# A change to a kernel

A Trainium2 kernel in raw Bass. Each change is traced through the code before it is run; then its result is given, and at the end why.

## The inputs

The reference program's inputs, by name, type and shape:

~~~text
x: float32 [8, 128, 64, 64]
L0_conv_w_theta: float32 [64, 128]
L0_conv_w_phi: float32 [64, 128]
L0_conv_w_g: float32 [64, 128]
L0_conv_w_last: float32 [128, 64]
L1_conv_conv_w: float32 [64, 128, 3, 3]
L1_conv_bn1_g: float32 [64]
L1_conv_bn1_b: float32 [64]
L1_conv_bn1_m: float32 [64]
L1_conv_bn1_v: float32 [64]
L1_conv_cg1_w: float32 [4, 64, 1, 1]
L1_conv_cg1_b: float32 [4]
L1_conv_cgbn_g: float32 [4]
L1_conv_cgbn_b: float32 [4]
L1_conv_cgbn_m: float32 [4]
L1_conv_cgbn_v: float32 [4]
L1_conv_cg2_w: float32 [64, 4, 1, 1]
L1_conv_cg2_b: float32 [64]
L1_conv_tau: float32 [8, 1, 1]
L2_conv_w: float32 [128, 128, 3, 3]
L2_conv_b_conv: float32 [128]
L2_conv_bias: float32 [128]
L2_conv_up_filter: float32 [12]
L2_conv_down_filter: float32 [12]
L3_conv_qkv_w: float32 [384, 128]
L3_conv_o1_w: float32 [128, 128]
L3_conv_o2_w: float32 [128, 128]
L3_conv_kln_w: float32 [8, 1, 16]
L3_conv_kln_b: float32 [8, 1, 16]
L3_conv_vln_w: float32 [8, 1, 16]
L3_conv_vln_b: float32 [8, 1, 16]
~~~

## The kernel

This version passes the check below. Parts that the changes do not touch are left out, as marked.

~~~python
import concourse.bass as bass
from concourse import mybir
from contextlib import ExitStack
import numpy as np
B, C, H, W = 8, 128, 64, 64
N = H * W
CB = 64
BW = 512
ROW_STEP = 28
LEAD = 6
PAD_STEPS = (5, 8, 11, 14, 17, 20, 25)
ZW = C + 2
NB = N // BW
MC = N // 128
Z_STEPS, SCALE_STEPS, BACK_STEP, ADD_STEP = (5, 9), (7, 11), 13, 15
NS, NPH, NPL = 3, 6, 4
DIRECT = (MC // 2 - 1, MC - 1)
ADDS = MC - 3
TAPS = 9
MID = 4
# ... lines 21 to 28 stand in the diff
HU = 2 * HC + 6
HK = HU // 2
NR = HU - 128
WR = (128 - 12) // 2 + 1
RC = 12
# ... lines 34 to 44 stand in the diff
TG = 7
NT, ND = -(-H // TG), -(-CR // TG)
GS = 13
SETUP = 12
# ... lines 49 to 54 stand in the diff
    return ap.unsqueeze(dim).broadcast_to(shape)
def build(nc, T, out):
    f32, f32r = mybir.dt.float32, mybir.dt.float32r
    ALU, ACT, AX = mybir.AluOpType, mybir.ActivationFunctionType, mybir.AxisListType
    ctx = ExitStack()
    with ctx:
# ... lines 61 to 66 left out
        X = sb("X", [C, N])
        Xi = X[:, :].rearrange("p (h w) -> p h w", h=H)
        ident = sb("ident", [128, 128])
# ... lines 70 to 72 left out
        w1s = sb("w1s", [C, TAPS, 2 * CB], f32r)
# ... lines 74 to 79 left out
        hdft, wdft, iwdft, ihdft = sb("hdft", [128, 2 * KH]), sb("wdft", [128, 128]), sb("iwdft", [128, 128]), sb("ihdft", [128, W])
# ... lines 81 to 83 left out
        b3, upm, dnm = sb("b3", [C, 3]), sb("upm", [HC, HU]), sb("dnm", [HK, 2, DW])
        upH, upL = sb("upH", [128, HU], f32r), sb("upL", [128, HU], f32r)
        upf = sb("upf", [C, 12])
        dnw = sb("dnw", [128, W])
        dnr = sb("dnr", [RC * NR, RC, W - WR])
        wkvc, wkm = sb("wkvc", [C, 2 * C]), sb("wkm", [C, 2 * HEADS])
# ... lines 90 to 95 left out
        def place(name, at, shape, dt=f32):
            size = -(-int(np.prod(shape[1:])) * 4 // 64) * 64
            assert at + size <= ARENA, name
            return nc.alloc_sbuf_tensor_at(name, shape, dt, offset=arena_at + at), at + size
        ThH, at = place("ThH", 0, [128, N], f32r)
        PhS, at = place("PhS", at, [128, N], f32r)
        ThL, at = place("ThL", at, [CB + 2, N], f32r)
        PhA, at = place("PhA", at, [CB + 2, N], f32r)
        gA, at = place("gA", at, [128, MC, 2 * CB + 1], f32r)
        PH, at = place("PH", at, [128, NPH, BW], f32r)
        PL, at = place("PL", at, [128, NPL, BW], f32r)
        sumA, at = place("sumA", at, [128, 2, BW])
        sumB, at = place("sumB", at, [128, BW])
        YH, at = place("YH", at, [128, BW])
        YL, at = place("YL", at, [128, BW])
        rec, at = place("rec", at, [128, 4])
        Zs, at = place("Zs", at, [128, 4, C])
        mx8, at = place("mx8", at, [128, 2, 4, NB])
        mxHL, at = place("mxHL", at, [128, 4, 2])
# ... lines 115 to 122 stand in the diff
        F1, at = place("F1", at, [128, CR, H])
        T1, at = place("T1", at, [128, KH, CR])
        FF, at = place("FF", at, [128, KH, CB])
        FFh, at = place("FFh", at, [128, 2, CB])
        SG, at = place("SG", at, [128, KH, CB])
        RG, at = place("RG", at, [128, KH * H])
# ... lines 129 to 134 stand in the diff
        XhL, at = place("XhL", at, [HC, HC, C], f32r)
        Xc, ax = place("Xc", at, [128, HC * HC])
        Z, at = place("Z", at, [HK, 2, W, C])
        XrH, ax = place("XrH", ax, [128, C, NR], f32r)
        XrL, ax = place("XrL", ax, [128, C, NR], f32r)
# ... lines 140 to 152 stand in the diff
        rs3, at = place("rs3", at, [128, 4, 32])
        uu, at = place("uu", pads_at, [128, 2, BW])
        tt, at = place("tt", at, [128, 2, BW])
        oo, at = place("oo", at, [128, 2, BW])
        w1, at = place("w1", 0, [C, TAPS, CB])
        w3, at = place("w3", at, [C, TAPS, C])
        wkv, at = place("wkv", at, [C, 2 * C])
        bank = [ctx.enter_context(nc.psum_tensor(f"bank{i}", [128, BW], f32)) for i in range(8)]
        psT = (bank[2], bank[3], bank[6], bank[7])
# ... lines 162 to 173 left out
        xr_padded, xg_padded = sem("xr_padded"), sem("xg_padded")
        mx_step, rec_ready, gh_done = sem("mx_step"), sem("rec_ready"), sem("gh_done")
        names = """setup zero1 p1H_done p1L_done c1_ready c1_moved c1_summed f_done tr_ready tr_act tr_dve
            gram_ready gram_step ffh_done ht_ready ht_act ht_dve wt_ready wt_act r_ready r_done sg_ready sg_done cg_used
            of_ready sq_done sqs_ready root_done xa_done il_ready il_act il_dve ik_ready abs_done xb_done
# ... lines 179 to 192 left out
        def plain(engine):
            engine.nop(nofuse=True)
# ... lines 195 to 200 left out
        def _(sp):
            for dst, name in weights:
                sp.dma_start(dst[tuple([slice(None)] * len(T[name].shape))], T[name]).then_inc(w_in, 16)
            for k in range(NB):
                sp.dma_start(X[:, k * BW:(k + 1) * BW], x_v[0, :, k * BW:(k + 1) * BW]).then_inc(x_in[k], 16)
            def finish(b, more):
                for k in range(NB):
# ... lines 208 to 210 left out
                    if more:
                        sp.wait_ge(t_done, b * NB + (k + 1) + START)
                        sp.dma_start(X[:, ck], x_v[b + 1, :, ck]).then_inc(x_in[k], 16)
# ... lines 214 to 236 left out
        def _(pe):
            def keep_warm(to, n):
                for _ in range(n):
                    pe.matmul(to[:, :], w3H[:, 0, :], w3H[:, 0:4, :], start=True, stop=True)
# ... lines 241 to 308 left out
            def one(b, j, par):
                g = b * NB + j
                for i in range(MC):
                    T = j * MC + i
# ... lines 313 to 327 left out
                    if not is_last(j):
                        to, s = ahead(T + LEAD)
# ... lines 330 to 340 left out
            def conv1(b):
                for r in range(NB):
# ... lines 343 to 353 left out
                    for t in range(TAPS):
                        ky, kx = divmod(t, 3)
# ... lines 356 to 360 left out
            def spectra(b):
# ... lines 362 to 401 left out
                for k in range(KH):
                    half = FFh[:, k // 32, :] if k % 32 == 0 else FF[:, k, :]
                    last = pe.matmul(bank[4][0:CB, 0:CB], FF[:, k, :], half, start=k == 0, stop=k == KH - 1)
                last.then_inc(gram_ready, 1)
            def channel_attention(b):
                pe.wait_ge(gram_step, b * GS + 13)
                for r in range(NB):
                    if r >= 2:
                        pe.wait_ge(sq_done, b * NB + (r - 1))
                    pe.matmul(bank[2 + r % 2][:, :], att[:, :], Fc[:, r * BW:(r + 1) * BW], start=True, stop=True).then_inc(of_ready, 1)
# ... lines 412 to 419 left out
            def gates(b):
                pe.wait_ge(cg_used, (b + 1) * 5)
                for q in range(16):
# ... lines 423 to 427 left out
                    if q == 6:
                        pe.wait_ge(gram_step, b * GS + 5)
                        plain(pe)
                        pe.matmul(bank[4][0:CB, CB:2 * CB], gram[:, :], dmat[:, :], start=True, stop=True).then_inc(gram_step, 1)
                    if q == 12:
                        pe.wait_ge(gram_step, b * GS + 11)
                        plain(pe)
                        pe.matmul(bank[4][0:CB, 2 * CB:3 * CB], aexp[:, :], ident[0:CB, 0:CB], start=True, stop=True).then_inc(gram_step, 1)
            def inverse(b):
                pe.wait_ge(il_act, (b + 1) * 8)
                pe.wait_ge(il_dve, (b + 1) * 8)
                for q in range(8):
                    if q >= 2:
                        pe.wait_ge(abs_done, b * 8 + (q - 1))
                    for s in range(8):
# ... lines 443 to 482 stand in the diff
                def down(g):
                    pe.wait_ge(ry_done, b * NRG + (g + 1))
                    if g >= 2:
                        pe.wait_ge(zr_done, b * NRG + (g - 1))
                    n, k = chans(g) * (W - WR), chans(g) * NR
                    for h in range(2):
# ... lines 489 to 502 stand in the diff
                    pe.wait_ge(s1_done, G - 1 + START)
                    for c in range(2):
                        ps = bank[s][0:HC, c * HU:(c + 1) * HU]
                        pe.matmul(ps, XgH[:, s, c, :], upH[:, :], start=True, stop=False)
                        pe.matmul(ps, XgH[:, s, c, :], upL[:, :], start=False, stop=False)
                        last = pe.matmul(ps, XgL[:, s, c, :], upH[:, :], start=False, stop=True)
                    last.then_inc(s1_ready, 1)
                def up_columns(G, s):
                    pe.wait_ge(s1_done, G + 1 + START)
                    pe.wait_ge(y_done, G - 1 + START)
                    ps = bank[2 + 2 * s][:, 0:2 * HU]
                    pe.matmul(ps, upH[:, 0:128], S1H[:, s, :], start=True, stop=False)
                    pe.matmul(ps, upH[:, 0:128], S1L[:, s, :], start=False, stop=False)
                    pe.matmul(ps, upL[:, 0:128], S1H[:, s, :], start=False, stop=True).then_inc(s2_ready, 1)
                def down_columns(G, s):
                    pe.wait_ge(y_done, G + 1 + START)
                    pe.wait_ge(z_done, G - 1 + START)
                    for c in range(2):
                        for h in range(2):
                            last = pe.matmul(bank[6 + s][0:HK, (c * 2 + h) * W:(c * 2 + h + 1) * W],
                                             Yt[:, s, c * HU + h * HK:c * HU + (h + 1) * HK], dnw[:, :], start=True, stop=True)
                    last.then_inc(s3_ready, 1)
# ... lines 525 to 530 stand in the diff
                        G = b * NGR + j * 2 + s
                        up_rows(G + 2, s)
                        up_columns(G + 1, 1 - s)
                        down_columns(G, s)
                up_columns(G0 + (NGR - 1), 1)
                down_columns(G0 + (NGR - 2), 0)
                down_columns(G0 + (NGR - 1), 1)
            def down_rows(b, p):
                if p == 0:
                    keep_warm(bank[2], 4)
                    pe.wait_ge(z_done, (b + 1) * NGR + START)
                if p == 7:
                    pe.wait_ge(z_added, b + 1)
                if p >= 2:
                    pe.wait_ge((s4_act, s4_dve)[p % 2], b * 4 + p // 2)
# ... lines 546 to 561 stand in the diff
                    for s in range(2):
                        for h in range(2):
                            last = pe.matmul(bank[4 + h][0:CH + 1, 0:CH + 1], kvn[:, q % 2, 4 * s + 2 * h, :], kvn[:, q % 2, 4 * s + 2 * h + 1, :],
# ... lines 565 to 568 left out
                for q in range(NG3 + 3):
# ... lines 570 to 575 left out
                    if q >= NG3 - 1:
                        keep_warm(bank[1], 2)
                keep_warm(bank[2], 2)
# ... lines 579 to 582 left out
                keep_warm(bank[2], 2)
# ... lines 584 to 592 left out
                keep_warm(bank[2], 2)
                pe.wait_ge(mi_done, b + 1)
                pe.matmul(bank[0][:, C:2 * C], MI[:, :], o1t[:, :], start=True, stop=True).then_inc(gt_ready, 1)
            def mlp(b):
# ... lines 597 to 601 left out
                keep_warm(bank[2], 2)
                pe.wait_ge(gt_done, b + 1)
                for k in range(NB):
                    if k >= 2:
                        pe.wait_ge(u_done, b * NB + (k - 1))
                    pe.matmul(bank[k % 2][:, :], GTm[:, :], X[:, k * BW:(k + 1) * BW], start=True, stop=True).then_inc(u_ready, 1)
# ... lines 608 to 610 left out
            def layers(b):
                conv1(b)
                spectra(b)
                gates(b)
# ... lines 615 to 622 stand in the diff
            pe.wait_ge(w_in, 16 * len(weights))
            pe.wait_ge(consts, 1)
            pe.wait_ge(setup, SETUP)
            with pe.Fori(0, B) as b:
# ... lines 627 to 629 left out
                plain(pe)
                keep_warm(bank[0], 6)
# ... lines 632 to 641 left out
                keep_warm(psYL, 4)
# ... lines 643 to 645 left out
        def _(act):
            def prep(b):
                for k in range(NB):
                    ck = slice(k * BW, (k + 1) * BW)
                    act.wait_ge(th_ready, b * NB + (k + 1))
                    act.activation(ThH[:, ck], bank[k % 2][:, :], ACT.Copy).then_inc(thH_done, 1)
                    act.wait_ge(ph_ready, b * NB + (k + 1))
                    act.activation(PhS[:, ck], bank[(2, 5)[k % 2]][:, :], ACT.Copy).then_inc(phH_done, 1)
                    act.wait_ge(g_ready, b * NB + (k + 1))
                    act.activation(gA[:, 4 * k:4 * k + 4, 1:CB + 1], bank[6 + k % 2][:, 0:4 * CB].rearrange("p (s k) -> p s k", s=4), ACT.Copy).then_inc(gh_done, 1)
            def row(g, blk):
                act.wait_ge(row_ready, g + 1)
                act.activation(ThL[CB:CB + 2, blk], psZ[CB:CB + 2, :], ACT.Copy).then_inc(row_written, 1)
            def padded1(b, k):
                act.wait_ge(zero1, b + 1)
                act.wait_ge(x1_done, b * NB + (k + 1) + START)
                act.activation(PH1[:, DIL + 8 * k:DIL + 8 * k + 8, DIL:DIL + W], Xi[:, 8 * k:8 * k + 8, :], ACT.Copy).then_inc(p1H_done, 1)
            def save_high(g, j):
# ... lines 664 to 666 left out
                act.activation(YH[:, :], psYH[:, :], ACT.Copy).then_inc(yH_saved, 1)
            def one(b, j, par):
                g = b * NB + j
                for i in range(MC):
                    T = j * MC + i
# ... lines 672 to 682 left out
                    act.activation(PH[:, T % NPH, :], psS[T % NS][:, :], ACT.Copy).then_inc(ph_done, 1)
# ... lines 684 to 687 left out
            def layer1(b):
                def feature(r):
                    act.wait_ge(c1_summed, b * NB + (r + 1))
                    act.activation(Fc[0:CB, r * BW:(r + 1) * BW], c1s[:, r % 2, :], ACT.Gelu, bias=bn1b[:, :], scale=bn1s[:, :]).then_inc(f_done, 1)
                for r in range(NB):
                    act.wait_ge(c1_ready, b * NB + (r + 1))
                    act.activation(c1t[:, r % 2, :], bank[r % 2][CB:128, :], ACT.Copy).then_inc(c1_moved, 1)
# ... lines 695 to 700 left out
                for q in range(0, NT, 2):
                    h0, h1 = TG * q, min(TG * q + TG, H)
                    act.wait_ge(tr_ready, b * NT + (q + 1))
                    act.activation(F1[0:W, :, h0:h1], bank[2 + q % 2][0:W, 0:(h1 - h0) * CR].rearrange("p (h c) -> p c h", c=CR), ACT.Copy).then_inc(tr_act, 1)
# ... lines 705 to 710 left out
                for q in range(5):
                    k0, k1 = 8 * q, min(8 * q + 8, KH)
                    act.wait_ge(r_ready, b * 5 + (q + 1))
                    act.activation(RG[0:MID, k0 * H:k1 * H], bank[2 + q % 2][0:MID, 0:(k1 - k0) * H], ACT.Gelu, bias=cgb[:, :], scale=cgs[:, :]).then_inc(r_done, 1)
                for q in range(5):
                    k0, k1 = 8 * q, min(8 * q + 8, KH)
                    act.wait_ge(wt_ready, b * 5 + (q + 1))
                    act.activation(FF[:, k0:k1, :], bank[q % 2][:, 0:(k1 - k0) * CB].rearrange("p (k c) -> p k c", c=CB), ACT.Copy).then_inc(wt_act, 1)
# ... lines 719 to 724 left out
                for q in range(0, 16, 2):
# ... lines 726 to 729 left out
                    if q == 0:
                        act.wait_ge(gram_step, b * GS + 2)
                        act.activation(den[:, 0:1], gdiag[:, 0:1], ACT.Sqrt, scale=2.0, bias=eps6[0:CB, :]).then_inc(gram_step, 1)
                    if q == 8:
                        act.wait_ge(gram_step, b * GS + 8)
                        act.activation(aexp[:, :], alog[:, :], ACT.Exp, bias=amax[:, 0:1], accum_out=asum[:, 0:1]).then_inc(gram_step, 1)
# ... lines 736 to 748 left out
                def padded2(q):
                    act.wait_ge(xb_done, b * 8 + (q + 1))
                    act.activation(PH2[:, 2 + 8 * q:10 + 8 * q, 2:2 + W], Xi[:, 8 * q:8 * q + 8, :], ACT.Copy).then_inc(p2H_done, 1)
                act.wait_ge(zero2, b + 1)
                act.wait_ge(xa_done, (b + 1) * 8)
                for q in range(8):
                    act.wait_ge(ik_ready, b * 8 + (q + 1))
                    if q >= 2:
                        act.wait_ge(xb_done, b * 8 + (q - 1))
                    act.activation(absv[CB:128, q % 2, :], bank[2 + q % 2][CB:128, :], ACT.Abs).then_inc(abs_done, 1)
                    if q >= 1:
# ... lines 760 to 779 stand in the diff
                def relus(G, s):
                    act.wait_ge(s2_ready, G + 1)
                    act.wait_ge(y_done, G - 1 + START)
                    act.activation(Rl[:, s, :], bank[2 + 2 * s][:, 0:2 * HU], ACT.Relu, scale=0.8 * GAIN).then_inc(relu_done, 1)
# ... lines 784 to 794 left out
            def layer3(b):
                def deviations(q):
                    act.wait_ge(ss_done, b * NG3 + (q + 1))
# ... lines 798 to 805 stand in the diff
                        resampled(q // 2 + 2)
                    act.wait_ge(tok_ready, b * NG3 + (q + 1))
                    if q >= 2:
                        act.wait_ge(ss_done, b * NG3 + (q - 1))
                    act.activation(sq3[:, q % 2, :], psT[q % 4][:, :], ACT.Square).then_inc(sq3_done, 1)
# ... lines 811 to 827 left out
            act.activation(bn1s[:, :], bn[:, 3:4], ACT.Sqrt, bias=eps5[0:CB, :]).then_inc(setup, 1)
            act.activation(cgs[:, :], cgp[:, 4:5], ACT.Sqrt, bias=eps5[0:MID, :]).then_inc(setup, 1)
# ... lines 830 to 838 left out
        def _(v):
            def prep(b):
                for k in range(NB):
# ... lines 842 to 846 left out
                    v.tensor_tensor(ThL[0:CB, ck], bank[k % 2][0:CB, :], ThH[0:CB, ck].bitcast(f32), ALU.subtract).then_inc(thL_done, 1)
# ... lines 848 to 851 left out
                    v.tensor_tensor(PhS[CB:128, ck], bank[(2, 5)[k % 2]][CB:128, :], PhS[CB:128, ck].bitcast(f32), ALU.subtract).then_inc(phL_done, 1)
                    v.wait_ge(gh_done, b * NB + (k + 1))
                    v.tensor_tensor(gA[:, 4 * k:4 * k + 4, CB + 1:2 * CB + 1], bank[6 + k % 2][:, 0:4 * CB].rearrange("p (s k) -> p s k", s=4),
                                    gA[:, 4 * k:4 * k + 4, 1:CB + 1].bitcast(f32), ALU.subtract).then_inc(g_done, 1)
                for s in range(MC - 4, MC):
                    maximum(b, 0, s)
            def maximum(b, j, s):
                k, t = divmod(s, 4)
                v.wait_ge(a_ready, b * (2 * NB * MC) + (2 * (j * MC + s + 1) + START))
                v.reduce_max(mx8[:, j % 2, t, k:k + 1], psA[s % 2][:, :], AX.X).then_inc(a_used, 1)
            def maxima(b, j):
                v.wait_ge(a_used, b * (NB * MC) + (j + 1) * MC)
                v.reduce_max(psZ[:, 0:4], mx8[:, j % 2, :, :], AX.X)
                v.reduce_max(mxHL[:, :, 0].bitcast(f32r), mx8[:, j % 2, :, :], AX.X).then_inc(mx_step, 1)
                v.wait_ge(mx_step, b * NB + (j + 1))
                v.tensor_tensor(mxHL[:, :, 1], psZ[:, 0:4], mxHL[:, :, 0], ALU.subtract).then_inc(mx_ready, 1)
            def padded1(b, k):
                v.wait_ge(p1H_done, b * NB + (k + 1))
                r = slice(DIL + 8 * k, DIL + 8 * k + 8)
                v.tensor_tensor(PL1[:, r, DIL:DIL + W], Xi[:, 8 * k:8 * k + 8, :], PH1[:, r, DIL:DIL + W].bitcast(f32), ALU.subtract).then_inc(p1L_done, 1)
            def scaled(b, j, half):
                v.wait_ge(z_ready, b * (2 * NB) + (2 * j + half + 1))
# ... lines 874 to 877 left out
            def add(b, j):
# ... lines 879 to 883 left out
            def one(b, j, par):
                for i in range(MC):
                    T = j * MC + i
# ... lines 887 to 892 left out
                    to, s = ahead(T + LEAD - 1)
# ... lines 894 to 905 left out
            def layer1(b):
# ... lines 907 to 918 left out
                for q in range(1, NT, 2):
                    h0, h1 = TG * q, min(TG * q + TG, H)
                    v.wait_ge(tr_ready, b * NT + (q + 1))
                    v.tensor_copy(F1[0:W, :, h0:h1], bank[2 + q % 2][0:W, 0:(h1 - h0) * CR].rearrange("p (h c) -> p c h", c=CR)).then_inc(tr_dve, 1)
# ... lines 923 to 930 left out
                for q in range(5):
                    k0, k1 = 8 * q, min(8 * q + 8, KH)
                    v.wait_ge(sg_done, b * 5 + (q + 1))
                    v.tensor_tensor(GT[:, k0:k1, :], FF[:, k0:k1, :], SG[:, k0:k1, :], ALU.mult).then_inc(cg_used, 1)
# ... lines 935 to 950 left out
                v.tensor_scalar(rden[:, 1:2], rden[:, 0:1], tauc[:, 0:1], 2.0, ALU.mult, ALU.mult).then_inc(gram_step, 1)
# ... lines 952 to 954 left out
                v.scalar_tensor_tensor(out=alog[:, :], in0=bank[4][0:CB, CB:2 * CB], scalar=rden[:, 1:2], in1=headneg[:, :], op0=ALU.mult, op1=ALU.add).then_inc(gram_step, 1)
                v.wait_ge(gram_step, b * GS + 7)
                v.tensor_reduce(amax[:, 0:1], alog[:, :], AX.X, ALU.max, negate=True).then_inc(gram_step, 1)
# ... lines 958 to 961 left out
                v.tensor_scalar(aexp[:, :], aexp[:, :], asum[:, 1:2], None, ALU.mult).then_inc(gram_step, 1)
# ... lines 963 to 967 left out
                for r in range(NB):
                    v.wait_ge(root_done, b * NB + (r + 1))
                    ck = slice(r * BW, (r + 1) * BW)
                    v.tensor_tensor(X[0:CB, ck], X[0:CB, ck], rtv[:, r % 2, :], ALU.add).then_inc(xa_done, 1)
                def padded2(q):
                    v.wait_ge(p2H_done, b * 8 + (q + 1))
                    r = slice(2 + 8 * q, 10 + 8 * q)
                    v.tensor_tensor(PL2[:, r, 2:2 + W], Xi[:, 8 * q:8 * q + 8, :], PH2[:, r, 2:2 + W].bitcast(f32), ALU.subtract).then_inc(p2L_done, 1)
                for q in range(8):
                    v.wait_ge(abs_done, b * 8 + (q + 1))
                    xs = X[CB:128, q * BW:(q + 1) * BW]
                    v.tensor_tensor(xs, xs, absv[CB:128, q % 2, :], ALU.add).then_inc(xb_done, 1)
                    if q >= 1:
# ... lines 981 to 1022 stand in the diff
                    v.scalar_tensor_tensor(out=Yt[:, s, :], in0=bank[2 + 2 * s][:, 0:2 * HU], scalar=0.2 * GAIN, in1=Rl[:, s, :],
                                           op0=ALU.mult, op1=ALU.add).then_inc(y_done, 1)
                def keep(G, s, c):
                    v.wait_ge(s3_ready, G + 1 + START)
                    v.tensor_copy(Z[:, :, :, c], bank[6 + s][0:HK, 0:4 * W].rearrange("p (c q w) -> p q w c", c=2, q=2)).then_inc(z_done, 1)
                def rest(G, s):
                    v.wait_ge(s1h_done, G + 1)
                    v.tensor_tensor(S1L[0:HC, s, :], bank[s][0:HC, 0:2 * HU], S1H[0:HC, s, :].bitcast(f32), ALU.subtract).then_inc(s1_done, 1)
# ... lines 1031 to 1042 left out
                keep(G0 + (NGR - 2), 0, slice(C - 4, C - 2))
                keep(G0 + (NGR - 1), 1, slice(C - 2, C))
                v.wait_ge(z_done, (b + 1) * NGR + START)
                v.tensor_tensor(Z[:, :, WR:W, :], Z[:, :, WR:W, :], Zr[:, :, :, :], ALU.add).then_inc(z_added, 1)
# ... lines 1047 to 1054 stand in the diff
                        resampled((q - 2) // 2 + 3)
                    if q < NG3:
                        v.wait_ge(sq3_done, b * NG3 + (q + 1))
                        v.reduce_sum(ss3[:, q % 4, :], sq3[:, q % 2, :].rearrange("p (g d) -> p g d", d=HD), AX.X).then_inc(ss_done, 1)
# ... lines 1059 to 1061 left out
                    if q >= 2:
# ... lines 1063 to 1066 left out
                        v.tensor_tensor(kvn[:, p % 2, :, 0:CH].rearrange("p a (g d) -> p a g d", d=HD),
                                        psT[p % 4][:, :].rearrange("p (a g d) -> p a g d", g=HG, d=HD),
                                        rep(rs3[:, p % 4, :].rearrange("p (a g) -> p a g", g=HG), 3, HD), ALU.mult).then_inc(kvn_done, 1)
# ... lines 1070 to 1082 left out
                v.tensor_tensor(MI[:, :], bank[0][:, 0:C], ident[:, :], ALU.add).then_inc(mi_done, 1)
                v.wait_ge(gt_ready, b + 1)
                v.tensor_copy(GTm[:, :], bank[0][:, C:2 * C]).then_inc(gt_done, 1)
                for k in range(NB):
                    v.wait_ge(o2_ready, b * NB + (k + 1))
                    v.wait_ge(o_done, b * NB + max(k - 1, 0) + START)
                    v.tensor_tensor(tt[:, k % 2, :], bank[6 + k % 2][:, :], X[:, k * BW:(k + 1) * BW], ALU.add).then_inc(t_done, 1)
# ... lines 1090 to 1098 left out
            v.tensor_tensor(rden[0:MID, 0:1], cgp[:, 0:1], cgp[:, 3:4], ALU.subtract).then_inc(setup, 1)
            v.wait_ge(setup, 6)
            v.tensor_tensor(amax[:, 0:1], bn[:, 2:3], bn1s[:, :], ALU.mult)
            v.tensor_tensor(amax[0:MID, 1:2], rden[0:MID, 0:1], cgs[:, :], ALU.mult).then_inc(setup, 1)
# ... lines 1103 to 1111 left out
            v.tensor_copy(upH[0:HC, :], upm[:, :]).then_inc(ups, 1)
# ... lines 1113 to 1121 left out
            v.reduce_sum(wkm[:, :], wkv[:, :].rearrange("p (g d) -> p g d", d=HD), AX.X).then_inc(setup, 1)
# ... lines 1123 to 1139 left out
        def _(pool):
# ... lines 1141 to 1148 left out
            def sums(b, j, par):
                g = b * NB + j
                for i in range(2, MC):
                    if i in DIRECT:
                        continue
                    T = j * MC + i
                    to = sumB[:, :] if i % 2 else sumA[:, par, :]
                    of = PH[:, (T - 2) % NPH, :].bitcast(f32) if i < 4 else to
# ... lines 1157 to 1164 left out
                    pool.tensor_tensor(to, of, PH[:, T % NPH, :].bitcast(f32), ALU.add).then_inc(sum_step, 1)
                pool.wait_ge(sum_step, g * ADDS + (ADDS - 1))
                plain(pool)
                pool.tensor_tensor(sumA[:, par, :], sumA[:, par, :], sumB[:, :], ALU.add).then_inc(sum_step, 1)
            with pool.Fori(0, B) as b:
# ... lines 1170 to 1175 left out
                for k in range(NB):
# ... lines 1177 to 1180 left out
                    if k == 3:
                        for q in range(2):
                            pool.wait_ge(out_sem[q], b * (NB // 2) * 16 + START)
                        plain(pool)
# ... lines 1185 to 1189 left out
                plain(pool)
                pool.memset(Fc[CB:128, :], 0.0)
                pool.memset(F1[H:128, :, :], 0.0)
# ... lines 1193 to 1195 left out
                plain(pool)
# ... lines 1197 to 1199 left out
                plain(pool)
# ... lines 1201 to 1203 left out
                plain(pool)
                zeros((PH2, PL2), 2, zero2)
                pool.wait_ge(xb_done, (b + 1) * 8)
# ... lines 1207 to 1214 stand in the diff
                pool.wait_ge(xg_padded, b + 1)
                pool.wait_ge(xt_dve, (b + 1) * XT)
                plain(pool)
                with pool.Fori(0, NGR // 2) as j:
                    for s in range(2):
                        pool.wait_ge(s1_ready, b * NGR + j * 2 + (s - 1) + START)
                        plain(pool)
                        pool.tensor_copy(XgH[0:HC, s, :, :], XhH[:, :, bass.ds((j * 2 + s) * 2, 2)].rearrange("p w c -> p c w")).then_inc(xg_done, 1)
                        pool.tensor_copy(XgL[0:HC, s, :, :], XhL[:, :, bass.ds((j * 2 + s) * 2, 2)].rearrange("p w c -> p c w")).then_inc(xg_done, 1)
def host(inp):
# ... lines 1225 to 1236 left out
    z["ident"] = np.eye(128, dtype=np.float32)
    g = lambda n: np.asarray(inp[n])
    z["w1"] = g("L1_conv_conv_w").reshape(CB, C, TAPS).transpose(1, 2, 0)
# ... lines 1240 to 1261 left out
    up = np.zeros((HC, HU), np.float32)
# ... lines 1263 to 1283 left out
    for name, part in (("lnk", "k"), ("lnv", "v")):
        w, bias = [g(f"L3_conv_{part}ln_{n}").reshape(2, CH) for n in "wb"]
# ... lines 1286 to 1288 left out
def kernel(**inputs):
# ... lines 1290 to 1294 left out
    T = {k: nc.dram_tensor(k, v.shape, _mybir.dt.float32, kind="ExternalInput").ap() for k, v in arrays.items()}
# ... lines 1296 to 1299 left out
~~~

## The check

Each version is built for the chip and then run in the instruction-level simulator with its race detector on. The run must end, and the outputs must be finite and agree with the reference within bounds. A version can fail by a data race, a semaphore race, a deadlock, NaN or inf, wrong values, a read of memory that it has not written, or a refusal by the build. The simulator fills memory that was never written with NaN and refuses most reads of bytes that still belong to an earlier tile. The race detector takes semaphore waits and drains, with what follows from them, as order. Queue order serves between TensorE's matmuls and transposes, except in the row-tile case below; on another engine it does not order a compute instruction's write after an earlier compute instruction's read, whatever the distance. It also counts as data races, when nothing orders them, two engines on one PSUM bank and 32-partition quadrant, reads included; two matmuls from different row tiles of one tiling mode into one bank and quadrant; and two Pool instructions in which different Q7 cores both read or both write the same 16 partitions, the cores being counted from each operand's start partition. A wait on an engine's compute instruction covers its earlier compute instructions. Most reads of SBUF or PSUM bytes last written under another tensor's name are refused, padding included.

## Change 1, to the kernel above

~~~diff
--- before.py
+++ after.py
@@ -21,8 +21,7 @@
 CR = CB + MID
 KH = W // 2 + 1
 DIL = 3
-XT = 20
-FIR = 36
+FIR = 12
 HP1 = H + 2 * DIL
 HP2 = H + 4
 HC = H + 2
@@ -34,11 +33,15 @@
 NRG = -(-C // RC)
 CROWS = 6
 NR2 = HC // CROWS
+CONV_ORDER = [0, 1, NR2 - 1, *range(2, NR2 - 1)]
+TG3 = CROWS // 2
+FIR_AT, XR_AT, PAST_AT = 3, 4, 5
+XR = 3
+XT = 2 * NR2 + XR
 HEADS, HD = 8, 16
 EPS_BN = 1e-5
 GAIN = float(np.sqrt(2.0))
 NG3 = N // 256
-ORDER = [0, 4, 1, 5, 2, 6, 3, 7]
 CH, HG = C // 2, 4
 DW = 2 * H
 NGR = C // 2
@@ -49,6 +52,13 @@
 START = 4
 def chans(g):
     return min(RC, C - RC * g)
+def turned(e, half):
+    return 2 * e + half + (XR if e >= XR_AT else 0)
+def conv_rows(e, half):
+    return CROWS * CONV_ORDER[e] + TG3 * half
+def past_round(e, third):
+    g = 3 * (e - PAST_AT) + third
+    return g if 0 <= g < NRG + 2 else None
 def rep(ap, dim, n):
     shape = list(ap.unsqueeze(dim).shape)
     shape[dim] = n
@@ -115,8 +125,6 @@
         pads_at = at
         PH1, at = place("PH1", pads_at, [128, HP1, HP1], f32r)
         PL1, _ = place("PL1", at, [128, HP1, HP1], f32r)
-        PH2, at = place("PH2", pads_at, [128, HP2, HP2], f32r)
-        PL2, _ = place("PL2", at, [128, HP2, HP2], f32r)
         c1t, at = place("c1t", 0, [CB, 2, BW])
         c1s, at = place("c1s", at, [CB, 2, BW])
         Fc, at = place("Fc", at, [128, N])
@@ -129,6 +137,8 @@
         GT, at = place("GT", at, [128, KH, CB])
         U, at = place("U", at, [128, H, CB])
         absv, at = place("absv", at, [128, 2, BW])
+        PH2, at = place("PH2", at, [128, HP2, HP2], f32r)
+        PL2, small_at = place("PL2", at, [128, HP2, HP2], f32r)
         sqv, at = place("sqv", 0, [128, 2, BW])
         rtv, at = place("rtv", at, [CB, 2, BW])
         XhH, at = place("XhH", 0, [HC, HC, C], f32r)
@@ -140,13 +150,13 @@
         Xcr, ax = place("Xcr", ax, [C, HC, NR // 2, 2])
         RlR, ax = place("RlR", ax, [RC * NR, 2, HU])
         YtR, ax = place("YtR", ax, [RC * NR, 2, HU])
+        Zr, at = place("Zr", small_at, [HK, 2, W - WR, C])
         XgH, at = place("XgH", at, [128, 2, 2, HC], f32r)
         XgL, at = place("XgL", at, [128, 2, 2, HC], f32r)
         S1H, at = place("S1H", at, [128, 2, 2 * HU], f32r)
         S1L, at = place("S1L", at, [128, 2, 2 * HU], f32r)
         Rl, at = place("Rl", at, [128, 2, 2 * HU])
         Yt, at = place("Yt", at, [128, 2, 2 * HU])
-        Zr, at = place("Zr", at, [HK, 2, W - WR, C])
         sq3, at = place("sq3", 0, [128, 2, BW])
         ss3, at = place("ss3", at, [128, 4, 32])
         sd3, at = place("sd3", at, [128, 4, 32])
@@ -443,40 +453,53 @@
                         last = pe.matmul(bank[2 + q % 2][CB:128, s * W:(s + 1) * W], U[:, 8 * q + s, :], ihdft[:, :], start=True, stop=True)
                     last.then_inc(ik_ready, 1)
             def conv2(b):
-                for r in range(NR2):
+                for e, r in enumerate(CONV_ORDER):
                     pe.wait_ge(p2H_done, b * NB + min((CROWS * r + CROWS - 1) // 8 + 1, NB))
                     pe.wait_ge(p2L_done, b * NB + min((CROWS * r + CROWS - 1) // 8 + 1, NB))
-                    if r >= 2:
-                        pe.wait_ge(c2_done, b * NR2 + (r - 1))
+                    if e >= 2:
+                        pe.wait_ge(c2_done, b * NR2 + (e - 1))
                     n = 0
                     for t in range(TAPS):
                         ky, kx = divmod(t, 3)
                         for wt, part in ((w3H, PH2), (w3H, PL2), (w3L, PH2)):
-                            last = pe.matmul(bank[r % 2][:, 0:CROWS * HC], wt[:, t, :], part[:, CROWS * r + ky:CROWS * r + ky + CROWS, kx:kx + HC],
+                            last = pe.matmul(bank[e % 2][:, 0:CROWS * HC], wt[:, t, :], part[:, CROWS * r + ky:CROWS * r + ky + CROWS, kx:kx + HC],
                                              start=n == 0, stop=n == 3 * TAPS - 1)
                             n += 1
-                    last.then_inc(c2_ready, 1)
-            def rows_first(b):
-                pe.wait_ge(c2_done, (b + 1) * NR2)
-                for q in range(17):
-                    if q >= 4:
-                        pe.wait_ge(xt_dve, b * XT + (q - 3))
-                    for s in range(min(4, HC - 4 * q)):
-                        last = pe.transpose(bank[2 + q % 4][0:HC, s * C:(s + 1) * C], Xc[:, 4 * q + s::HC], ident[:, :])
+                        if t == TAPS - 1:
+                            last.then_inc(c2_ready, 1)
+                            if e == XR_AT:
+                                turn_last(b)
+                        if t % 3 == 2:
+                            if e >= 1 and t < TAPS - 1:
+                                turn(b, e - 1, t // 3)
+                            past(b, past_round(e, t // 3))
+                turn(b, NR2 - 1, 0)
+                turn(b, NR2 - 1, 1)
+                keep_warm(bank[0], 6)
+            def turn(b, e, half):
+                q = turned(e, half)
+                pe.wait_ge(c2_done, b * NR2 + (e + 1))
+                if e >= 1:
+                    pe.wait_ge(xt_dve, b * XT + (turned(e - 1, half) + 1))
+                for s in range(TG3):
+                    row = conv_rows(e, half) + s
+                    last = pe.transpose(bank[2 + half][0:HC, s * C:(s + 1) * C], Xc[:, row * HC:(row + 1) * HC], ident[:, :])
+                last.then_inc(xt_ready, 1)
+            def turn_last(b):
+                rows_ = Xcr[:, :, :, :].rearrange("p w m k -> p (w m k)")
+                pe.wait_ge(fir_step, (b + 1) * FIR)
+                for k in range(XR):
+                    for s in range(min(4, NR - 4 * k)):
+                        last = pe.transpose(bank[4 + k][0:HC, s * C:(s + 1) * C], rows_[:, 4 * k + s::NR], ident[:, :])
                     last.then_inc(xt_ready, 1)
-                columns_ = Xcr[:, :, :, :].rearrange("p h m k -> p (h m k)")
-                pe.wait_ge(fir_step, (b + 1) * FIR)
-                for q in range(17, XT):
-                    pe.wait_ge(xt_dve, b * XT + (q - 3))
-                    for s in range(min(4, NR - 4 * (q - 17))):
-                        last = pe.transpose(bank[2 + q % 4][0:HC, s * C:(s + 1) * C], columns_[:, 4 * (q - 17) + s::NR], ident[:, :])
-                    last.then_inc(xt_ready, 1)
-            def past(b):
-                def up(g):
+            def past(b, g):
+                def up():
+                    if g == 0:
+                        pe.wait_ge(xt_dve, b * XT + (2 * XR_AT + XR))
                     if g >= 2:
                         pe.wait_ge(ry_done, b * NRG + (g - 1))
                     of = slice(g * RC * NR, (g * RC + chans(g)) * NR)
-                    ps = bank[g % 2][0:chans(g) * NR, 0:HU]
+                    ps = bank[4 + g % 2][0:chans(g) * NR, 0:HU]
                     pe.matmul(ps, xrH[:, of], upH[:, :], start=True, stop=False)
                     pe.matmul(ps, xrH[:, of], upL[:, :], start=False, stop=False)
                     pe.matmul(ps, xrL[:, of], upH[:, :], start=False, stop=True).then_inc(r1_ready, 1)
@@ -489,14 +512,11 @@
                         last = pe.matmul(bank[6 + g % 2][0:HK, h * n:(h + 1) * n], YtR[0:k, g % 2, h * HK:(h + 1) * HK], dnr[0:k, 0:chans(g), :], start=True, stop=True)
                     last.then_inc(r3_ready, 1)
                 xrH, xrL = [t[:, :, :].rearrange("p c k -> p (c k)") for t in (XrH, XrL)]
-                pe.wait_ge(xt_dve, (b + 1) * XT)
-                for g in range(NRG + 2):
+                if g is not None:
                     if g < NRG:
-                        up(g)
+                        up()
                     if g >= 2:
                         down(g - 2)
-                keep_warm(bank[2], 4)
-                pe.wait_ge(zr_done, (b + 1) * NRG)
             def resample(b):
                 def up_rows(G, s):
                     pe.wait_ge(xg_done, 2 * (G + 1))
@@ -525,6 +545,7 @@
                 G0 = b * NGR
                 up_rows(G0, 0)
                 up_rows(G0 + 1, 1)
+                pe.wait_ge(zr_done, (b + 1) * NRG)
                 up_columns(G0, 0)
                 with pe.Fori(0, NGR // 2 - 1) as j:
                     for s in range(2):
@@ -546,16 +567,15 @@
                 for s in range(8):
                     for h in range(2):
                         n = min(DW, BW - s * H)
-                        last = pe.matmul(bank[p % 2][:, s * H:s * H + n], Z[:, h, 8 * ORDER[p] + s, :], dnm[:, h, 0:n], start=h == 0, stop=h == 1)
+                        last = pe.matmul(bank[p % 2][:, s * H:s * H + n], Z[:, h, 8 * p + s, :], dnm[:, h, 0:n], start=h == 0, stop=h == 1)
                 last.then_inc(s4_ready, 1)
             def keys_values(b):
                 def tokens(q):
-                    pe.wait_ge(s4_act, b * 4 + (q // 4 + 1))
-                    pe.wait_ge(s4_dve, b * 4 + (q // 4 + 1))
+                    pe.wait_ge((s4_act, s4_dve)[q // 2 % 2], b * 4 + (q // 4 + 1))
                     if q >= 4:
                         pe.wait_ge(kvn_done, b * NG3 + (q - 3))
                     for s in range(2):
-                        last = pe.matmul(psT[q % 4][:, s * 2 * C:(s + 1) * 2 * C], X[:, 2 * q + s::W // 2], wkvc[:, :], start=True, stop=True)
+                        last = pe.matmul(psT[q % 4][:, s * 2 * C:(s + 1) * 2 * C], X[:, 256 * q + 128 * s:256 * q + 128 * (s + 1)], wkvc[:, :], start=True, stop=True)
                     last.then_inc(tok_ready, 1)
                 def product(q):
                     pe.wait_ge(kvn_done, b * NG3 + (q + 1))
@@ -615,8 +635,6 @@
                 channel_attention(b)
                 inverse(b)
                 conv2(b)
-                rows_first(b)
-                past(b)
                 resample(b)
                 keys_values(b)
                 mlp(b)
@@ -760,20 +778,35 @@
                         padded2(q - 1)
                 padded2(7)
             def layer2(b):
-                for r in range(NR2):
-                    act.wait_ge(c2_ready, b * NR2 + (r + 1))
-                    act.activation(Xc[:, r * CROWS * HC:(r + 1) * CROWS * HC], bank[r % 2][:, 0:CROWS * HC], ACT.Identity, bias=b3[:, 2:3]).then_inc(c2_done, 1)
-                act.wait_ge(xr_padded, b + 1)
-                for q in range(XT):
-                    n = min(4, HC - 4 * q) if q < 17 else min(4, NR - 4 * (q - 17))
-                    to = XhH[:, 4 * q:4 * q + n, :] if q < 17 else XrH[0:HC, :, 4 * (q - 17):4 * (q - 17) + n].rearrange("p c k -> p k c")
+                def turn(e, half):
+                    q, r = turned(e, half), conv_rows(e, half)
                     act.wait_ge(xt_ready, b * XT + (q + 1))
-                    act.activation(to, bank[2 + q % 4][0:HC, 0:n * C].rearrange("p (w c) -> p w c", w=n), ACT.Copy).then_inc(xt_act, 1)
-                for g in range(NRG):
-                    act.wait_ge(r1_ready, b * NRG + (g + 1))
-                    if g >= 2:
-                        act.wait_ge(ry_done, b * NRG + (g - 1))
-                    act.activation(RlR[0:chans(g) * NR, g % 2, :], bank[g % 2][0:chans(g) * NR, 0:HU], ACT.Relu, scale=0.8 * GAIN).then_inc(rr_done, 1)
+                    act.activation(XhH[:, r:r + TG3, :], bank[2 + half][0:HC, 0:TG3 * C].rearrange("p (w c) -> p w c", w=TG3), ACT.Copy).then_inc(xt_act, 1)
+                def turn_last():
+                    act.wait_ge(xr_padded, b + 1)
+                    for k in range(XR):
+                        q, n = 2 * XR_AT + k, min(4, NR - 4 * k)
+                        act.wait_ge(xt_ready, b * XT + (q + 1))
+                        act.activation(XrH[0:HC, :, 4 * k:4 * k + n].rearrange("p c k -> p k c"), bank[4 + k][0:HC, 0:n * C].rearrange("p (w c) -> p w c", w=n), ACT.Copy).then_inc(xt_act, 1)
+                def past(g):
+                    if g is not None and g < NRG:
+                        k = chans(g) * NR
+                        act.wait_ge(r1_ready, b * NRG + (g + 1))
+                        if g >= 2:
+                            act.wait_ge(ry_done, b * NRG + (g - 1))
+                        act.activation(RlR[0:k, g % 2, :], bank[4 + g % 2][0:k, 0:HU], ACT.Relu, scale=0.8 * GAIN).then_inc(rr_done, 1)
+                for e, r in enumerate(CONV_ORDER):
+                    for third in range(3):
+                        if third == 2:
+                            act.wait_ge(c2_ready, b * NR2 + (e + 1))
+                            act.activation(Xc[:, r * CROWS * HC:(r + 1) * CROWS * HC], bank[e % 2][:, 0:CROWS * HC], ACT.Identity, bias=b3[:, 2:3]).then_inc(c2_done, 1)
+                            if e == XR_AT:
+                                turn_last()
+                        elif e >= 1:
+                            turn(e - 1, third)
+                        past(past_round(e, third))
+                turn(NR2 - 1, 0)
+                turn(NR2 - 1, 1)
                 def saved(G, s):
                     act.wait_ge(s1_ready, G + 1 + START)
                     act.activation(S1H[0:HC, s, :], bank[s][0:HC, 0:2 * HU], ACT.Copy).then_inc(s1h_done, 1)
@@ -798,8 +831,7 @@
                     act.activation(sd3[:, q % 4, :], ss3[:, q % 4, :], ACT.Sqrt, scale=1.0 / (HD - 1)).then_inc(sd_done, 1)
                 def resampled(p):
                     act.wait_ge(s4_ready, b * 8 + (p + 1))
-                    w = slice(8 * ORDER[p], 8 * ORDER[p] + 8)
-                    act.activation(Xi[:, :, w], bank[p % 2][:, :].rearrange("p (w h) -> p h w", w=8), ACT.Copy).then_inc(s4_act, 1)
+                    act.activation(X[:, p * BW:(p + 1) * BW], bank[p % 2][:, :], ACT.Copy).then_inc(s4_act, 1)
                 resampled(0)
                 for q in range(NG3):
                     if q % 4 == 0 and q // 2 + 2 < 8:
@@ -981,42 +1013,59 @@
                         padded2(q - 1)
                 padded2(7)
             def layer2(b):
-                image = Xc[:, :].rearrange("p (h w) -> p h w", h=HC)
-                for part, (block_, r0, r1) in enumerate(((6, 0, 36), (9, 36, 54), (NR2, 54, HC))):
-                    v.wait_ge(c2_done, b * NR2 + block_)
+                image = Xc[:, :].rearrange("p (h w) -> p w h", h=HC)
+                def last_rows():
+                    v.wait_ge(c2_done, b * NR2 + (CONV_ORDER.index(NR2 - 1) + 1))
                     n = 0
                     for d in range(4, -2, -1):
                         m = min(NR // 2, 2 + d)
                         for p in range(2):
-                            tap, to, of = upf[:, 2 * d + p + 2:2 * d + p + 3], Xcr[:, r0:r1, 0:m, p], image[:, r0:r1, 64 - d:64 - d + m]
+                            tap, to, of = upf[:, 2 * d + p + 2:2 * d + p + 3], Xcr[:, :, 0:m, p], image[:, :, 64 - d:64 - d + m]
                             if n >= 2:
-                                v.wait_ge(fir_step, b * FIR + (part * 12 + n - 1))
+                                v.wait_ge(fir_step, b * FIR + (n - 1))
                                 v.scalar_tensor_tensor(out=to, in0=of, scalar=tap, in1=to, op0=ALU.mult, op1=ALU.add).then_inc(fir_step, 1)
                             else:
                                 v.tensor_scalar(to, of, tap, None, ALU.mult).then_inc(fir_step, 1)
                             n += 1
-                v.wait_ge(xr_padded, b + 1)
-                for q in range(XT):
-                    n = min(4, HC - 4 * q) if q < 17 else min(4, NR - 4 * (q - 17))
-                    to, of = [t[0][:, 4 * q:4 * q + n, :] if q < 17 else t[1][0:HC, :, 4 * (q - 17):4 * (q - 17) + n].rearrange("p c k -> p k c")
-                              for t in ((XhL, XrL), (XhH, XrH))]
+                def turn(e, half):
+                    q, r = turned(e, half), conv_rows(e, half)
                     v.wait_ge(xt_act, b * XT + (q + 1))
-                    v.tensor_tensor(to, bank[2 + q % 4][0:HC, 0:n * C].rearrange("p (w c) -> p w c", w=n), of.bitcast(f32), ALU.subtract).then_inc(xt_dve, 1)
+                    v.tensor_tensor(XhL[:, r:r + TG3, :], bank[2 + half][0:HC, 0:TG3 * C].rearrange("p (w c) -> p w c", w=TG3), XhH[:, r:r + TG3, :].bitcast(f32), ALU.subtract).then_inc(xt_dve, 1)
+                def turn_last():
+                    v.wait_ge(xr_padded, b + 1)
+                    for k in range(XR):
+                        q, n = 2 * XR_AT + k, min(4, NR - 4 * k)
+                        to, of = [t[0:HC, :, 4 * k:4 * k + n].rearrange("p c k -> p k c") for t in (XrL, XrH)]
+                        v.wait_ge(xt_act, b * XT + (q + 1))
+                        v.tensor_tensor(to, bank[4 + k][0:HC, 0:n * C].rearrange("p (w c) -> p w c", w=n), of.bitcast(f32), ALU.subtract).then_inc(xt_dve, 1)
                 def kept(g):
+                    n = 2 * chans(g) * (W - WR)
                     v.wait_ge(r3_ready, b * NRG + (g + 1))
                     v.tensor_copy(Zr[:, :, :, g * RC:g * RC + chans(g)],
-                                  bank[6 + g % 2][0:HK, 0:2 * chans(g) * (W - WR)].rearrange("p (h c w) -> p h w c", h=2, c=chans(g))).then_inc(zr_done, 1)
-                for g in range(NRG):
-                    v.wait_ge(rr_done, b * NRG + (g + 1))
-                    if g >= 2:
-                        v.wait_ge(r3_ready, b * NRG + (g - 1))
-                    k = chans(g) * NR
-                    v.scalar_tensor_tensor(out=YtR[0:k, g % 2, :], in0=bank[g % 2][0:k, 0:HU], scalar=0.2 * GAIN, in1=RlR[0:k, g % 2, :],
-                                           op0=ALU.mult, op1=ALU.add).then_inc(ry_done, 1)
+                                  bank[6 + g % 2][0:HK, 0:n].rearrange("p (h c w) -> p h w c", h=2, c=chans(g))).then_inc(zr_done, 1)
+                def past(g):
+                    if g is None:
+                        return
+                    if g < NRG:
+                        k = chans(g) * NR
+                        v.wait_ge(rr_done, b * NRG + (g + 1))
+                        if g >= 2:
+                            v.wait_ge(r3_ready, b * NRG + (g - 1))
+                        v.scalar_tensor_tensor(out=YtR[0:k, g % 2, :], in0=bank[4 + g % 2][0:k, 0:HU], scalar=0.2 * GAIN, in1=RlR[0:k, g % 2, :],
+                                               op0=ALU.mult, op1=ALU.add).then_inc(ry_done, 1)
                     if g >= 2:
                         kept(g - 2)
-                kept(NRG - 2)
-                kept(NRG - 1)
+                for e in range(NR2):
+                    for third in range(3):
+                        if e == XR_AT and third == 2:
+                            turn_last()
+                        if e >= 1 and third < 2:
+                            turn(e - 1, third)
+                        past(past_round(e, third))
+                    if e == FIR_AT:
+                        last_rows()
+                turn(NR2 - 1, 0)
+                turn(NR2 - 1, 1)
                 def leaky(G, s):
                     v.wait_ge(relu_done, G + 1)
                     v.wait_ge(s3_ready, G - 1 + START)
@@ -1047,8 +1096,7 @@
             def layer3(b):
                 def resampled(p):
                     v.wait_ge(s4_ready, b * 8 + (p + 1))
-                    w = slice(8 * ORDER[p], 8 * ORDER[p] + 8)
-                    v.tensor_copy(Xi[:, :, w], bank[p % 2][:, :].rearrange("p (w h) -> p h w", w=8)).then_inc(s4_dve, 1)
+                    v.tensor_copy(X[:, p * BW:(p + 1) * BW], bank[p % 2][:, :]).then_inc(s4_dve, 1)
                 resampled(1)
                 for q in range(NG3 + 2):
                     if q % 4 == 2 and (q - 2) // 2 + 3 < 8:
@@ -1207,8 +1255,6 @@
                 plain(pool)
                 pool.memset(XrH[CB:128, :, :].bitcast(f32), 0.0)
                 pool.memset(XrL[CB:128, :, :].bitcast(f32), 0.0).then_inc(xr_padded, 1)
-                pool.wait_ge(c2_ready, (b + 1) * NR2)
-                plain(pool)
                 for part in (XgH, XgL, S1H, S1L):
                     last = pool.memset(part[CB:128].bitcast(f32), 0.0)
                 last.then_inc(xg_padded, 1)
~~~

### Trace

1. The diff, hunk by hunk.
 - Constants: FIR 36 to 12; CONV_ORDER = [0,1,10,2..9] (NR2 = 11); TG3 = 3; XR = 3; XT = 25; ORDER goes.
 - Helpers `turned`, `conv_rows`, `past_round`.
 - PH2/PL2 move behind absv; Zr moves to small_at, followed by XgH, XgL, S1H, S1L, Rl, Yt.
 - PE: conv2 interleaves `turn` (banks 2,3), `turn_last` (banks 4,5,6) and `past` (banks 4-7). `keep_warm(bank[0], 6)` is new, and the zr_done wait moves into resample.
 - PE layer 3: plain `8 * p + s`, contiguous tokens, one s4 wait.
 - ACT and DVE: matching reorder; `image` becomes "p w h"; contiguous X writes.
 - Pool: the c2_ready wait and its nop go.

2. Placement in bytes. Fc ends at 24576, F1 41984, T1 51008, FF 59456, FFh 59968, SG 68416, RG 76864, GT 85312, U 101696, absv 105792. PH2 (68·68·4 = 18496) ends at 124288, PL2 at 142784 = small_at. The second family: XhH 33792, XhL 67584, Xc 85056, XrH 90176, XrL 95296, Xcr 97984, RlR 99136, YtR 100288. Does anything written during conv2 land in PH2 or PL2? The highest end, 100288, is below 105792, so no. Zr occupies 142784–147904, past PL2.

3. Z covers 67584–133120, over Xc, the Xr family, PH2 and part of PL2. Its first write is `keep`, behind s3_ready from down_columns; PE gets there only after `pe.wait_ge(zr_done, (b + 1) * NRG)` and after all of conv2's matmuls. Covered.

4. Arena top: XgH 148992, XgL 150080, S1H 152320, S1L 154560, Rl 156800, Yt 159040. PL1 already reached 115200 + 2·19648 = 154496, so the printed maximum grows by 4544 bytes. ARENA's definition is left out, so the `assert` cannot be decided. The printed persistent tensors (X 16384, w1s 4608, the small tables) leave much of about 208 KiB, but a tight literal would refuse the build. This stays an open risk.

5. Removed Pool wait: may XgH..S1L be cleared before conv2 ends? Their bytes, 147904–154560, no longer meet PH2/PL2. They meet PL1, whose last reader is conv1, and `pool.wait_ge(xb_done, (b + 1) * 8)` is far later. The neighbouring memsets of XrH/XrL and XgH..S1L all start at partition 64, so core assignment agrees. Partitions 64 and 65 of XgH are rewritten by Pool copies only after the xg_padded wait.

6. The zeroing of PH2/PL2 now also touches 105792–115200 (sumA's tail, sumB, YH, YL, rec, Zs, mx8, mxHL). Those belong to attention, which feeds x1_done and so padded1. The old PH2 already overlaid PH1 and had to follow conv1; the line enforcing that is left out, but it is downstream of the new bytes' last use as well.

7. Early writes of XhH (old Fc, F1) by ACT: ACT has passed `xa_done, (b + 1) * 8`, and `turn` follows c2_ready, which covers PE's earlier reads. XhL is written behind xt_act. XrH and RlR lie over U, and c2_ready covers PE's reads of U. The Pool memset of XrH follows xb_done, which follows ik_ready.

8. Numbering of turns: e=0: 0,1; e=3: 6,7; the extra three: 8,9,10; e=4: 11,12; e=10: 23,24; total 25 = XT. PE issues turn(3,0), turn(3,1) at e=4 t=2,5 and turn_last at t=8. ACT and DVE call turn_last at e=4, third 2. All three agree, and the last two turns come after each loop.

9. Banks 2,3: turn(0,0) waits c2_done 1, an ACT instruction behind all Abs reads of those banks. turn(4,0) waits xt_dve 7, which is turn 6's DVE read, itself behind ACT's read. turn_last on banks 4–6 waits fir_step 12(b+1) from DVE, and c2_done 4 was already met. The conv group open in bank e%2 shares no bank with these, so no zero region clears its bits.

10. past: e=5 gives g=0,1,2; e=8 gives 9,10,11; e=9 gives 12, then None. up(0) waits xt_dve 11, freeing 4–6. up(2) waits ry_done 1. DVE's round 2 waits r3_ready 1 from down(0), which PE issues after up(2) and which needs ry_done 1 only. down(2) in round 4 needs zr_done 1, given by kept(0) in DVE's round 2. Could the engine orders lock? PE emits turn, then past; ACT and DVE consume in that order. At t=8 c2_ready precedes past on PE, and ACT's Xc write precedes its past. No cycle.

11. FIR: DVE runs last_rows after e=3. With "p w h" the slice 64-d:64-d+m spans rows 60–65, which is block 10, at order index 2; the wait is c2_done 3. Taps n=0,1 write all m=5, so Xcr is full. From n=2 the wait `n - 1` covers tap n-2. Twelve increments match FIR. ACT's concurrent Xc writes are to other rows.

12. Block order: e=2, r=10 waits p2H_done min(9, 8) = 8, and its rows end at padded index 67. Bank reuse counts e, as do c2_ready and c2_done. Consistent.

13. Values: each transpose takes one row of 66, so partitions become w and XhH is [w, h, c]; XrH from `rows_[:, 4 * k + s::NR]` is [w, c, row]. In `resample` the upsampling runs along w first, then along h. H equals W and the same tables serve both sides, so Z's third index is h and its dnm output is w, and bank[p%2] holds X in raster order at p·512. Only p=7 reads indices 59–63, and it waits z_added.

14. Tokens: q reads columns 256q..256q+255, block p = q//2. q=0 needs s4_act 1; q=6 needs s4_dve 2 (p=3); q=13 s4_act 4; q=15 s4_dve 4. Each matches the writer. The K/V product sums over tokens, so their order is immaterial.

15. resample start: keep_warm(bank[0]) follows turn(10,·), which waited c2_done 11, so ACT's bank 0 read is over. up_rows uses banks 0,1, which past no longer uses. up_columns on banks 2,4 follows xg_done (hence every xt_dve) and zr_done.

16. Forecast. No race, cycle or layout error appears in the printed lines. The riskiest new access is the writing of XhH through YtR while conv2 still reads PH2; they end at 100288, and PH2 starts behind absv at 105792. What remains is the unseen ARENA bound and hidden waits. A pass is expected.

Verdict before the run: it passes the check (chance of passing: 84 in 100).

### Result

The version passed the check. It also gave the right result on a Trainium2 chip.

## Why change 1 passed

A near version failed with a data race:

~~~text
PsumBankConflict: PSUM bank conflict (core 0): Activation READ(bank6) and the earlier PE WRITE(bank6) both use PSUM bank 6, partitions 0-31, and nothing orders them: the earlier instruction is PE instruction #2239 and engine Activation is only synchronized with PE instructions through #2224.
Prior Instruction I-4299 :  PE Matmult out=[dt.float32@bank6_set+256:[[512, 120], [1, 138]]] in=[dt.float32r@upH_sb_set:[[138, 128], [1, 138]], dt.float32r@XrL_87_set+120:[[1280, 128], [1, 120]]] start_tensor_calc=False stop_tensor_calc=True tile_size=(128, 128) tile_position=(0, 0)  update:S[r1_ready]++1
[cut]
~~~

From that version to this one (the hunks that bear on the fault; 6 others are left out):

~~~diff
--- before.py
+++ after.py
@@ -499,9 +497,8 @@
                     if g == 0:
                         pe.wait_ge(xt_dve, b * XT + (2 * XR_AT + XR))
-                        pe.wait_ge(abs_done, (b + 1) * 8)
                     if g >= 2:
                         pe.wait_ge(ry_done, b * NRG + (g - 1))
                     of = slice(g * RC * NR, (g * RC + chans(g)) * NR)
-                    ps = bank[6][0:chans(g) * NR, g % 2 * 256:g % 2 * 256 + HU]
+                    ps = bank[4 + g % 2][0:chans(g) * NR, 0:HU]
                     pe.matmul(ps, xrH[:, of], upH[:, :], start=True, stop=False)
                     pe.matmul(ps, xrH[:, of], upL[:, :], start=False, stop=False)
@@ -513,5 +510,5 @@
                     n, k = chans(g) * (W - WR), chans(g) * NR
                     for h in range(2):
-                        last = pe.matmul(bank[7][0:HK, g % 2 * 256 + h * n:g % 2 * 256 + (h + 1) * n], YtR[0:k, g % 2, h * HK:(h + 1) * HK], dnr[0:k, 0:chans(g), :], start=True, stop=True)
+                        last = pe.matmul(bank[6 + g % 2][0:HK, h * n:(h + 1) * n], YtR[0:k, g % 2, h * HK:(h + 1) * HK], dnr[0:k, 0:chans(g), :], start=True, stop=True)
                     last.then_inc(r3_ready, 1)
                 xrH, xrL = [t[:, :, :].rearrange("p c k -> p (c k)") for t in (XrH, XrL)]
@@ -798,5 +795,5 @@
                         if g >= 2:
                             act.wait_ge(ry_done, b * NRG + (g - 1))
-                        act.activation(RlR[0:k, g % 2, :], bank[6][0:k, g % 2 * 256:g % 2 * 256 + HU], ACT.Relu, scale=0.8 * GAIN).then_inc(rr_done, 1)
+                        act.activation(RlR[0:k, g % 2, :], bank[4 + g % 2][0:k, 0:HU], ACT.Relu, scale=0.8 * GAIN).then_inc(rr_done, 1)
                 for e, r in enumerate(CONV_ORDER):
                     for third in range(3):
@@ -1041,10 +1038,10 @@
                         to, of = [t[0:HC, :, 4 * k:4 * k + n].rearrange("p c k -> p k c") for t in (XrL, XrH)]
                         v.wait_ge(xt_act, b * XT + (q + 1))
-                        v.tensor_tensor(to, bank[2 + q % 4][0:HC, 0:n * C].rearrange("p (w c) -> p w c", w=n), of.bitcast(f32), ALU.subtract).then_inc(xt_dve, 1)
+                        v.tensor_tensor(to, bank[4 + k][0:HC, 0:n * C].rearrange("p (w c) -> p w c", w=n), of.bitcast(f32), ALU.subtract).then_inc(xt_dve, 1)
                 def kept(g):
                     n = 2 * chans(g) * (W - WR)
                     v.wait_ge(r3_ready, b * NRG + (g + 1))
                     v.tensor_copy(Zr[:, :, :, g * RC:g * RC + chans(g)],
-                                  bank[7][0:HK, g % 2 * 256:g % 2 * 256 + n].rearrange("p (h c w) -> p h w c", h=2, c=chans(g))).then_inc(zr_done, 1)
+                                  bank[6 + g % 2][0:HK, 0:n].rearrange("p (h c w) -> p h w c", h=2, c=chans(g))).then_inc(zr_done, 1)
                 def past(g):
                     if g is None:
@@ -1055,5 +1052,5 @@
                         if g >= 2:
                             v.wait_ge(r3_ready, b * NRG + (g - 1))
-                        v.scalar_tensor_tensor(out=YtR[0:k, g % 2, :], in0=bank[6][0:k, g % 2 * 256:g % 2 * 256 + HU], scalar=0.2 * GAIN, in1=RlR[0:k, g % 2, :],
+                        v.scalar_tensor_tensor(out=YtR[0:k, g % 2, :], in0=bank[4 + g % 2][0:k, 0:HU], scalar=0.2 * GAIN, in1=RlR[0:k, g % 2, :],
                                                op0=ALU.mult, op1=ALU.add).then_inc(ry_done, 1)
                     if g >= 2:
~~~

The deciding rule is in the check and in the Trainium skill's PSUM page: two engines may not touch one bank and 32-partition quadrant unordered, even at different columns. PE can run a `past` round ahead of ACT, as it could in the loop before the change; interleaving leaves banks 0 and 1 to conv2, so the hand-over of banks 4–7 is the weak place.

The near version put every `up` in `bank[6]`, at columns `g % 2 * 256`. The reported write `bank6_set+256`, with 120 partitions and `XrL_87_set+120`, is `up` for g=1. For g=0 and g=1 no `ry_done` wait applies, so PE could write columns 256–393 while ACT's Relu for g=0 read columns 0–137. ACT was synchronized only through #2224, not #2239. The ACT instruction's text is cut, so that Relu is the likely partner; `turn_last` there used banks 2, 3 and 4.

This version writes `bank[4 + g % 2]`. Rounds 0 and 1 use different banks, and `up` for g=2 reuses bank 4 only after `pe.wait_ge(ry_done, b * NRG + (g - 1))`. That increment is DVE's read, itself behind `rr_done`, ACT's read. `down` had the same fault in `bank[7]` (not run as such); `bank[6 + g % 2]` with the `zr_done` wait closes it. The kernel before the change alternated `bank[g % 2]` likewise.

The trace in hindsight. Step 10 has the waits that guard each bank's reuse, which the near version had too: up(2) on `ry_done` 1 and down(2) on `zr_done` 1. It uses them only to rule out a cycle; no step says that alternating banks keep round 1's PE write off the bank that ACT reads for round 0. Step 9 covers banks for the transposes alone. Step 4's ARENA doubt is settled, since the build accepted the layout. Step 6 rests on a left-out line for the zeroing order, and the hidden waits named in step 16 raised no fault in the run.

To carry over. When stages are interleaved so that PE may run a round ahead, check for each PSUM bank that the next write waits for the last reader on every other engine; disjoint columns of one bank do not help.
